# A change to a kernel

A Trainium2 kernel in raw Bass. Each change is traced through the code before it is run; then its result is given, and at the end why.

## The inputs

The reference program's inputs, by name, type and shape:

~~~text
x: float32 [1250, 1024]
src: int32 [20000]
dst: int32 [20000]
edge_weight: float32 [20000]
L0_gnn_qmask: float32 [50, 60, 2]
L0_gnn_W1: float32 [1024, 512]
L0_gnn_b1: float32 [512]
L0_gnn_gate_w: float32 [4, 1024, 1]
L0_gnn_gate_b: float32 [4, 1]
L1_gnn_bias: float32 [1024]
L2_gnn_W: float32 [1024, 1024]
L2_gnn_b: float32 [1024]
L3_gnn_W: float32 [1024, 1024]
L3_gnn_a: float32 [1, 2048]
~~~

## The kernel

This version passes the check below. Parts that the changes do not touch are left out, as marked.

~~~python
from contextlib import ExitStack
import concourse.bass as bass
from concourse import mybir
ALU = mybir.AluOpType
ACT = mybir.ActivationFunctionType
AX_X = mybir.AxisListType.X
F32 = mybir.dt.float32
F32R = mybir.dt.float32r
BF16 = mybir.dt.bfloat16
F16 = mybir.dt.float16
I32 = mybir.dt.int32
I16 = mybir.dt.int16
P = 128
D = 1024
# ... lines 15 to 18 left out
T = -(-N // P)
NP = T * P
KT = D // P
WT_TILES = KT
WIN = 32
QW = P // WIN
WINDOWS = T * QW
CHUNKS = 5
# ... lines 27 to 30 left out
HALF = NP // 2
HT = T // 2
BANK = 512
GRP = 2
GROUPS = T // GRP
GC = GRP * P
# ... lines 37 to 48 left out
def build_program(nc, x, src, dst, edge_weight, w1, b1, gate_w, gate_b, bias1, w2, b2, w3, att, out):
# ... lines 50 to 55 left out
    R_X = R_C + T * NP * 2
# ... lines 57 to 68 left out
    def sem(name):
        return ctx.enter_context(nc.semaphore(name))
    def sems(name, n):
        return [sem(f"{name}{i}") for i in range(n)]
    ps = ctx.enter_context(nc.psum_tensor("ps", [P, 8 * BANK], F32))
    x1_dram = nc.dram_tensor("x_after_0", (NP, D), F32).ap()
    x2_dram = nc.dram_tensor("x_after_1", (NP, D), F32).ap()
    x3_dram = nc.dram_tensor("x_after_2", (NP, D), F32).ap()
    count_dram = nc.dram_tensor("count_rows", (NP, NP), I16).ap()
    wt_dram = nc.dram_tensor("weight_rows", (NP, D), F32).ap()
    xin = [at(f"xin{b}", [P, D], F32, R_X + b * 4 * KIB) for b in range(2)]
    xres = [at(f"xres{b}", [P, D], F32, R_X + (8 + 4 * b) * KIB) for b in range(2)]
# ... lines 81 to 85 left out
    wt_raw = at("wt_raw", [P, KT, D], F32, R_W + 32 * KIB)
    wt_hi = at("wt_hi", [P, KT, D], F32R, R_W)
    wt_lo = at("wt_lo", [P, KT, D], F32R, R_W + 32 * KIB)
    w_raw = at("w_raw", [P, KT, D], F32, R_Y + 32 * KIB)
    w_hi = at("w_hi", [P, KT, D], F32R, R_Y)
    w_lo = at("w_lo", [P, KT, D], F32R, R_Y + 32 * KIB)
# ... lines 92 to 97 left out
    PIECE = HALF * 4
# ... lines 99 to 101 left out
    mask = [at(f"mask{k}", [P, HALF], F32, piece[2 * k]) for k in range(SLOTS)]
    mask_lo = [at(f"mask_lo{k}", [P, HALF], F32R, piece[2 * k]) for k in range(SLOTS)]
    mask_hi = [at(f"mask_hi{k}", [P, HALF], F32R, piece[2 * k + 1]) for k in range(SLOTS)]
    y_all = at("y_all", [P, T, 2, D], F32R, R_Y + 64 * KIB)
# ... lines 106 to 109 left out
    att_all = [at(f"att_all{n}", [P, D], F32, R_X + (8 + 4 * n) * KIB) for n in range(2)]
# ... lines 111 to 116 left out
    al_all = at("al_all", [P, NP], F32, R_X)
    e_part = at("e_part", [P, GC], F32, R_X + 5 * KIB)
    e_sum = at("e_sum", [P, GC], F32, R_X + 6 * KIB)
    gat_sums = [at(f"gat_sums{j}", [P, D], F32, R_Y + (32 + 4 * j) * KIB) for j in range(GRP)]
    elu_neg = [at(f"elu_neg{j}", [P, D], F32, R_Y + (40 + 4 * j) * KIB) for j in range(GRP)]
    countT = at("countT", [P, T, NP], I16, R_C)
    count = at("count", [P, T, NP], I16, R_C)
# ... lines 124 to 132 left out
    ident_r = build("ident_r", [P, P], F32R)
    onehot = [[build(f"onehot{c}_{j}", [P, NP], BF16) for j in range(QW)] for c in range(2)]
    onehot += [[at(f"onehot{c}_{j}", [P, NP], BF16, R_Y + 20 * KIB + ((c - 2) * QW + j) * NP * 2) for j in range(QW)]
               for c in range(2, CHUNKS)]
    sel = [build(f"sel{b}", [P, 4, QW * CHUNKS, WIN], BF16) for b in range(2)]
    iota_f = build("iota_f", [P, NP], F32)
    iota_h = build("iota_h", [P, NP], F16)
    count_f = [build(f"count_f{b}", [P, NP], F32) for b in range(2)]
    count_r = [nc.alloc_sbuf_tensor_at(f"count_r{b}", [P, NP], F32R, offset=o[0] + (b - 2) * NP * 4) for b in range(2)]
    count_row = [build(f"count_row{b}", [P, NP], I16) for b in range(2)]
    weight_row = [build(f"weight_row{b}", [P, D], F32) for b in range(2)]
# ... lines 144 to 152 left out
    ones = small("ones", [P, P], F32)
# ... lines 154 to 166 left out
    captured = small("captured", [P, 1], F32)
# ... lines 168 to 174 left out
    rden = small("rden", [P, GRP, 2], F32)
    row_all = small("row_all", [P, D], F32)
# ... lines 177 to 218 left out
    onehot_used = sems("onehot_used", CHUNKS)
    counts_ready = sem("counts_ready")
    counts_copied = sem("counts_copied")
    weights_copied = sem("weights_copied")
    count_transposed = sems("count_transposed", 2)
# ... lines 224 to 226 left out
    weights_stored = sems("weights_stored", 2)
    captured_ready = sem("captured_ready")
    captured_summed = sem("captured_summed")
# ... lines 230 to 265 left out
    low_chain = sem("low_chain")
    low_ready = sem("low_ready")
    low_used = sem("low_used")
    agg_ready = sem("agg_ready")
    agg_read = sem("agg_read")
    agg_chain = sem("agg_chain")
    agg_landed = sems("agg_landed", 2)
    agg_stored = sems("agg_stored", 2)
    b2_landed = sem("b2_landed")
    bias1_landed = sem("bias1_landed")
    att_landed = sem("att_landed")
    count_landed = sem("count_landed")
    al_chain = sem("al_chain")
    al_ready = sem("al_ready")
    al_spread = sem("al_spread")
    e_summed = sem("e_summed")
    al_all_ready = sem("al_all_ready")
    logit_ready = sem("logit_ready")
    leaky_ready = sem("leaky_ready")
    exp_ready = sem("exp_ready")
    att_e_ready = sem("att_e_ready")
    att_hi_ready = sem("att_hi_ready")
    att_lo_ready = sem("att_lo_ready")
    att_used = sem("att_used")
    gat_ready = sem("gat_ready")
    gat_read = sem("gat_read")
    den_taken = sem("den_taken")
    elu_added = sem("elu_added")
    gat_pos_ready = sem("gat_pos_ready")
    gat_chain = sem("gat_chain")
    gat_neg_ready = sem("gat_neg_ready")
    gat_exp_ready = sem("gat_exp_ready")
    gat_landed = sems("gat_landed", 2)
    gat_added = sem("gat_added")
    gat_stored = sems("gat_stored", 2)
    al_copied = sem("al_copied")
# ... lines 302 to 314 stand in the diff
        if isinstance(i, int) and i < T - WT_TILES:
            return i if b == 0 else WT_TILES + i
        return 2 * i + b - (T - WT_TILES)
    def has_weights(i, b):
        return not isinstance(i, int) or built_tile(i, b) < WT_TILES
    def weight_slot(i, b):
        return i if isinstance(i, int) and i < T - WT_TILES else b
    def split_act(act, d, ks):
        for k in ks:
            if k % 2 == 0:
                act.wait_ge(w_landed[k // 2], 16 * (d.n + 1))
            nc.scalar.activation(W_HI[d.n][:, k, :], W_RAW[d.n][:, k, :], ACT.Copy).then_inc(w_hi_ready, 1)
    def split_dve(dve, d, ks):
        for k in ks:
            dve.wait_ge(w_hi_ready, KT * d.n + k + 1)
            nc.vector.tensor_tensor(W_LO[d.n][:, k, :], W_RAW[d.n][:, k, :], W_HI[d.n][:, k, :].bitcast(F32),
                                    ALU.subtract).then_inc(w_lo_ready, 1)
    def stats_dve(dve, d, i, b):
        t = 2 * i + b
        dve.wait_ge(xin_landed[b], 16 * d.pairs(i + 1))
        for half in range(2):
            nc.vector.bn_stats(stats[b][:, half, :], xin[b][:, half * 512:(half + 1) * 512]).then_inc(ln_chain, 1)
        settled(dve, ln_chain, LN_STEPS * d.tiles(t) + 2)
        nc.vector.bn_aggr(mv[b][:, :], stats[b][:, :, :].rearrange("p a s -> p (a s)")).then_inc(ln_chain, 1)
        dve.wait_ge(ln_chain, LN_STEPS * d.tiles(t) + 3)
        nc.vector.tensor_scalar(ln[b][:, 0:1], mv[b][:, 1:2], EPS_LN, None, ALU.add).then_inc(var_ready, 1)
    def scale_dve(dve, d, i, b):
        t = 2 * i + b
        ve, root, r0, q, c, scale = (ln[b][:, j:j + 1] for j in range(6))
        dve.wait_ge(root_ready, d.tiles(t + 1))
        nc.vector.reciprocal(r0, root).then_inc(ln_chain, 1)
        dve.wait_ge(ln_chain, LN_STEPS * d.tiles(t) + 4)
        nc.vector.scalar_tensor_tensor(q, r0, r0, ve, ALU.mult, ALU.mult).then_inc(ln_chain, 1)
        dve.wait_ge(ln_chain, LN_STEPS * d.tiles(t) + 5)
        nc.vector.tensor_scalar(c, q, -0.5, 1.5, ALU.mult, ALU.add).then_inc(ln_chain, 1)
        dve.wait_ge(ln_chain, LN_STEPS * d.tiles(t) + 6)
# ... lines 351 to 360 left out
    def transposed_act(act, d, i, b):
        t = 2 * i + b
        act.wait_ge(h_transposed[b], d.pairs(i + 1))
        nc.scalar.activation(hT_hi[b][:, :, :].rearrange("p k m -> p (k m)"), TRANSPOSED,
                             ACT.Copy).then_inc(hT_hi_ready, 1)
    def transposed_dve(dve, d, i, b):
        t = 2 * i + b
        dve.wait_ge(hT_hi_ready, d.tiles(t + 1))
        nc.vector.tensor_tensor(hT_lo[b][:, :, :].rearrange("p k m -> p (k m)"), TRANSPOSED,
                                hT_hi[b][:, :, :].rearrange("p k m -> p (k m)").bitcast(F32),
                                ALU.subtract).then_inc(hT_lo_ready, 1)
    def transpose_pe(pe, d, i, b):
# ... lines 373 to 375 left out
        for k in range(KT):
            last = nc.tensor.transpose(TRANSPOSED[:, k * P:(k + 1) * P], xin[b][:, k * P:(k + 1) * P], ident[:, :])
        last.then_inc(h_transposed[b], 1)
    def product_pe(pe, d, i, b, first, transpose_next):
        t = 2 * i + b
        hi, lo = W_HI[d.n], W_LO[d.n]
        pe.wait_ge(hT_lo_ready, d.tiles(t + 1))
        pe.wait_ge(product_read[b], d.pairs(i))
        for k in range(KT):
# ... lines 385 to 388 left out
            for left, rights in ((hT_hi[b], (hi, lo)), (hT_lo[b], (hi,))):
                for half in range(NHALF[d.n]):
                    for right in rights:
                        last = nc.tensor.matmul(PRODUCT[d.n][b][:, half * BANK:(half + 1) * BANK], left[:, k, :],
                                                right[:, k, half * BANK:(half + 1) * BANK],
                                                start=(k == 0 and left is hT_hi[b] and right is hi),
                                                stop=(k == KT - 1 and left is hT_lo[b]))
        last.then_inc(product_ready[b], 1)
    def dense_pe(pe, d, nxt=None, free=None, late=None, aside=None):
# ... lines 398 to 410 left out
        with pe.Fori(begin, HT - 1) as i:
# ... lines 412 to 415 left out
    def dense_dve(dve, d, finish, nxt=None, late=None, asides=None):
# ... lines 417 to 437 left out
        with dve.Fori(begin, HT - 1) as i:
# ... lines 439 to 454 left out
    def dense_act(act, d, finish, nxt=None, late=None):
# ... lines 456 to 462 left out
        with act.Fori(0, HT - 1) as i:
# ... lines 464 to 494 left out
    def _(sp):
# ... lines 496 to 502 left out
        with sp.Fori(1, HT - 1) as i:
# ... lines 504 to 527 left out
        for i in range(1, T - WT_TILES + 1):
            for b in range(2):
                load_next_edges(i, b, built_tile(i - 1, b) if has_weights(i - 1, b) else None)
        with sp.Fori(T - WT_TILES + 1, HT) as i:
# ... lines 532 to 535 left out
        with sp.If(whole == 0):
            sp.sem_inc(gen_stored, 1)
            with sp.Fori(0, T) as a:
                with sp.Fori(0, GENERAL_CHUNKS) as c:
# ... lines 540 to 546 left out
                sp.dma_start(wt_dram[rows(a), :], weight_row[0][:, :]).then_inc(gen_stored, 16)
                settled(sp, gen_stored, 32 * (a + 1) + 1)
        for b in range(2):
            sp.wait_ge(weights_stored[b], 16 * WT_TILES // 2)
# ... lines 551 to 553 left out
        with sp.Fori(0, GATES - 1) as r:
# ... lines 555 to 574 left out
        with sp.Fori(0, HT) as i:
# ... lines 576 to 596 left out
        sp.wait_ge(agg_read, 2 * GRP + T)
        with sp.Fori(2, HT) as i:
# ... lines 599 to 611 left out
        with sp.Fori(0, HT - 1) as i:
# ... lines 613 to 622 left out
    def _(pool):
        nc.gpsimd.memset(ones[:, :], 1.0).then_inc(consts_done, 1)
        nc.gpsimd.memset(zeros[:, :], 0.0).then_inc(consts_done, 1)
        pool.wait_ge(consts_done, 1)
        nc.gpsimd.affine_select(out=ident[:, :], in_=ones[:, :], pattern=[[-1, P]], compare_op=ALU.is_equal, fill=0.0,
# ... lines 628 to 630 left out
        nc.gpsimd.tensor_copy(ident_r[:, :], ident[:, :]).then_inc(consts_done, 1)
        nc.gpsimd.iota(firsts[:, :], [[WIN, WINDOWS]], base=0, channel_multiplier=0,
# ... lines 633 to 635 left out
        nc.gpsimd.iota(iota_f[:, :], [[1, NP]], base=0, channel_multiplier=0,
# ... lines 637 to 640 left out
        def first_half(i, b, n):
            if not isinstance(i, int) or i > 0:
                settled(pool, stored[b], 16 * d.pairs(i))
            pool.dma_start(xres[b][0:n, 0:HID], x[bass.ds((2 * i + b) * P, n), 0:HID]).then_inc(res_landed[b], 16)
            settled(pool, res_landed[b], 16 * d.pairs(i + 1))
            settled(pool, product_read[b], d.pairs(i + 1))
            nc.gpsimd.tensor_tensor(xres[b][:, 0:HID], xres[b][:, 0:HID], g[:, bass.ds(2 * i + b, 1), :].rearrange("p a n -> p (a n)"),
                                    ALU.add).then_inc(res_added, 1)
            settled(pool, res_added, d.tiles(2 * i + b + 1))
            pool.dma_start(x1_dram[rows(2 * i + b), 0:HID], xres[b][:, 0:HID]).then_inc(stored[b], 16)
        first_half(0, 0, P)
        first_half(0, 1, P)
        with pool.Fori(1, HT - 1) as i:
            first_half(i, 0, P)
            first_half(i, 1, P)
        def weight_parts(i, b):
            a = built_tile(i, b)
            settled(pool, ends_landed[b], 16 * 3 * QW * (i + 1))
            whole, rest, part = ew[b], ew_rest[b], ew_part[b]
            nc.gpsimd.tensor_copy(part[:, 0, :], whole[:, :]).then_inc(parts_chain, 1)
            settled(pool, parts_chain, SEL_PARTS * a + 1)
            nc.gpsimd.tensor_tensor(rest[:, 0, :], whole[:, :], part[:, 0, :], ALU.subtract).then_inc(parts_chain, 1)
            settled(pool, parts_chain, SEL_PARTS * a + 2)
            nc.gpsimd.tensor_copy(part[:, 1, :], rest[:, 0, :]).then_inc(parts_chain, 1)
            settled(pool, parts_chain, SEL_PARTS * a + 3)
            nc.gpsimd.tensor_tensor(rest[:, 1, :], rest[:, 0, :], part[:, 1, :], ALU.subtract).then_inc(parts_chain, 1)
            settled(pool, parts_chain, SEL_PARTS * a + 4)
            nc.gpsimd.tensor_copy(part[:, 2, :], rest[:, 1, :]).then_inc(parts_chain, 1)
            settled(pool, parts_chain, SEL_PARTS * a + 5)
            settled(pool, sel_ready, 2 * i + b + 1)
            for k in range(3):
                last = nc.gpsimd.tensor_tensor(sel[b][:, 1 + k, :, :], sel[b][:, 0, :, :],
                                               part[:, k, :].unsqueeze(2).to_broadcast([P, QW * CHUNKS, WIN]), ALU.mult)
            last.then_inc(wsel_ready, 1)
        weight_parts(0, 0)
        first_half(HT - 1, 0, P)
# ... lines 677 to 682 stand in the diff
            settled(pool, count_row_ready, n + 1)
            pool.dma_start(count_dram[rows(a), :], count_row[b][:, :]).then_inc(count_stored[b], 16)
            if has_weights(i, b):
                w = weight_slot(i, b)
                settled(pool, weights_copied, a + 1)
                pool.dma_start(wt_dram[rows(a), :], weight_row[w][:, :]).then_inc(weights_stored[w], 16)
        for i in range(T - WT_TILES):
            weight_parts(i + 1, 0)
            store_rows(i, 0)
            store_rows(i, 1)
        with pool.Fori(T - WT_TILES, HT - 1) as i:
            weight_parts(i, 1)
            store_rows(i, 0)
            weight_parts(i + 1, 0)
            store_rows(i, 1)
        weight_parts(HT - 1, 1)
        store_rows(HT - 1, 0)
        store_rows(HT - 1, 1, last=True)
        first_half(HT - 1, 1, N - (T - 1) * P)
        pool.wait_ge(complete_ready, 1)
        whole = pool.value_load(complete[0:1, 0:1], min_val=0, max_val=1)
        with pool.If(whole == 0):
            for b in range(2):
                pool.wait_ge(count_stored[b], 16 * HT)
            with pool.Fori(0, T) as a:
                settled(pool, gen_copied, 2 * (a + 1) + 1)
                nc.gpsimd.tensor_copy(count_row[0][:, :], count_f[0][:, :]).then_inc(gen_row_ready, 1)
        pool.sem_inc(built, 1)
        half = [xres[c % 2][:, c // 2 * HID:(c // 2 + 1) * HID] for c in range(4)]
        def load_half(t):
            n = min(P, N - t * P)
            pool.dma_start(half[t % 4][0:n, :], x[t * P:t * P + n, HID:D]).then_inc(half_landed[t % 4], 16)
        for b in range(2):
            pool.wait_ge(stored[b], 16 * d.pairs(HT))
        for t in range(4):
            load_half(t)
        for t in range(T):
# ... lines 720 to 723 left out
            pool.dma_start(x1_dram[t * P:(t + 1) * P, HID:D], half[t % 4]).then_inc(half_stored[t % 2], 16)
# ... lines 725 to 740 left out
            load1(0, b)
        with pool.Fori(0, HT - 1) as i:
            for b in range(2):
                store1(i, b)
                load1(i + 1, b)
        store1(HT - 1, 0)
        store1(HT - 1, 1)
        def load2(i, b):
            pool.dma_start(xres[b][:, :], x2_dram[rows(2 * i + b), :]).then_inc(agg_landed[b], 16)
        def store2(i, b):
            settled(pool, agg_read, 2 * GRP + 2 * i + b + 1)
            pool.dma_start(x3_dram[rows(2 * i + b), :], xres[b][:, :]).then_inc(agg_stored[b], 16)
            settled(pool, agg_stored[b], 16 * (i + 1))
        load2(0, 0)
        load2(0, 1)
        with pool.Fori(0, HT - 1) as i:
            for b in range(2):
                store2(i, b)
                load2(i + 1, b)
        for b in range(2):
            store2(HT - 1, b)
            pool.dma_start(att_all[b][:, :], att[0, b * D:(b + 1) * D].partition_broadcast(P)).then_inc(att_landed, 16)
        def sum_e(grp, s, first):
            n = T * grp + s
            settled(pool, att_e_ready, n + 1)
            if not first or s > 0:
                settled(pool, e_summed, n)
            if s == 0:
                nc.gpsimd.tensor_copy(e_part[:, :], att_e[s][:, :]).then_inc(e_summed, 1)
            elif s < T - 1:
                nc.gpsimd.tensor_tensor(e_part[:, :], e_part[:, :], att_e[s][:, :], ALU.add).then_inc(e_summed, 1)
            else:
                if not first:
                    settled(pool, gat_ready, GRP * grp)
                nc.gpsimd.tensor_tensor(e_sum[:, :], e_part[:, :], att_e[s][:, :], ALU.add).then_inc(e_summed, 1)
        for s in range(T):
            sum_e(0, s, True)
# ... lines 778 to 793 stand in the diff
        def take_rows(i, b, last=False):
            n, a = 2 * i + b, built_tile(i, b)
            act.wait_ge(count_transposed[b], i)
            if has_weights(i, b):
                act.wait_ge(counts_ready, a + 1)
            else:
                act.wait_ge(onehot_used[CHUNKS - 1], n + 1)
            nc.scalar.activation(count_r[b][:, :], COUNTS, ACT.Copy,
                                 accum_out=deg[:, bass.ds(a, 1)]).then_inc(counts_copied, 1)
            if has_weights(i, b) and not last:
                w = weight_slot(i, b)
                act.wait_ge(onehot_used[CHUNKS - 1], n + 1)
                if not isinstance(i, int) or i >= T - WT_TILES:
                    act.wait_ge(weights_stored[w], 16 * (i - (T - WT_TILES) // 2))
                nc.scalar.activation(weight_row[w][:, :], WEIGHTS, ACT.Copy).then_inc(weights_copied, 1)
            if not last:
                act.wait_ge(counts_copied, n + 1)
                act.wait_ge(count_stored[b], 16 * i)
                nc.scalar.activation(count_row[b][:, :], count_r[b][:, :].bitcast(F32), ACT.Copy).then_inc(count_row_ready, 1)
            act.wait_ge(count_transposed[b], i + 1)
            nc.scalar.activation(countT[:, :, bass.ds(a * P, P)], COUNT_T.rearrange("p (s n) -> p s n", n=P),
                                 ACT.Copy).then_inc(countT_ready, 1)
        for i in range(T - WT_TILES):
            for b in range(2):
                take_rows(i, b)
        with act.Fori(T - WT_TILES, HT - 1) as i:
            for b in range(2):
                take_rows(i, b)
        take_rows(HT - 1, 0)
        take_rows(HT - 1, 1, last=True)
        act.wait_ge(complete_ready, 1)
        whole = act.value_load(complete[0:1, 0:1], min_val=0, max_val=1)
        with act.If(whole == 0):
            act.wait_ge(count_row_ready, T)
            for b in range(2):
                act.wait_ge(weights_stored[b], 16 * WT_TILES // 2)
            act.sem_inc(gen_copied, 1)
            act.sem_inc(gen_countT_ready, 1)
            with act.Fori(0, T) as a:
                act.wait_ge(gen_summed, a + 1)
                act.wait_ge(gen_stored, 32 * a + 1)
                nc.scalar.activation(count_f[0][:, :], COUNTS, ACT.Copy,
                                     accum_out=deg[:, bass.ds(a, 1)]).then_inc(gen_copied, 1)
                nc.scalar.activation(weight_row[0][:, :], WEIGHTS, ACT.Copy).then_inc(gen_copied, 1)
                act.wait_ge(gen_transposed, a + 1)
                nc.scalar.activation(countT[:, :, bass.ds(a * P, P)], COUNT_T.rearrange("p (s n) -> p s n", n=P),
                                     ACT.Copy).then_inc(gen_countT_ready, 1)
            act.wait_ge(gen_countT_ready, T + 1)
        act.sem_inc(built, 1)
# ... lines 843 to 848 left out
        def tanh(q, r, h, s):
# ... lines 850 to 855 left out
            nc.scalar.activation(mask[k][:, :], U_ALL, ACT.Tanh, bias=v[:, s:s + 1]).then_inc(tanh_ready, 1)
# ... lines 857 to 860 left out
        def half_act(q, r, h, split, last=False):
# ... lines 862 to 902 left out
        with act.Fori(0, GATES - 1) as r:
# ... lines 904 to 908 left out
        def y_act(d, i, b):
            t = 2 * i + b
            act.wait_ge(product_ready[b], d.pairs(i + 1))
            if d.n == 2:
                nc.scalar.activation(y_all[:, bass.ds(t, 1), 0, :].rearrange("p a n -> p (a n)"), PRODUCT[d.n][b], ACT.Identity,
                                     scale=dis[:, 1, bass.ds(t, 1)]).then_inc(y_hi_ready, 1)
            else:
                nc.scalar.activation(y_all[:, bass.ds(t, 1), 0, :].rearrange("p a n -> p (a n)"), PRODUCT[d.n][b],
# ... lines 917 to 932 left out
        with act.Fori(2, GROUPS - 1) as grp:
# ... lines 934 to 947 left out
        ALL = slice(0, D)
        def gat_take(m, j, cols=ALL, first=True):
            act.wait_ge(gat_ready, m + 1)
            if first:
                nc.scalar.activation(rden[:, j, 0:1], DEN[j][:, 0:1], ACT.Copy).then_inc(den_taken, 1)
            nc.scalar.activation(gat_sums[j][:, cols], AGG[j][:, cols], ACT.Copy).then_inc(gat_read, 1)
# ... lines 954 to 958 left out
        def attention_act(grp, steps, first, last):
            for s in steps:
# ... lines 961 to 965 left out
                if first and s == HT + 2:
                    act.wait_ge(al_spread, 2)
                    nc.scalar.activation(al_all[:, AL_FIRST * P:NP], TRANSPOSED[:, 0:NP - AL_FIRST * P],
                                         ACT.Copy).then_inc(al_all_ready, 1)
                if not first and s == 2:
                    for j in range(GRP):
                        gat_take(GRP * (grp - 1) + j, j)
                if not first and s in (5, 6):
                    elu_act(GRP * (grp - 1) + s - 5, s - 5)
        def attention_start():
            act.wait_ge(al_spread, 1)
            nc.scalar.activation(al_all[:, 0:AL_FIRST * P], TRANSPOSED, ACT.Copy).then_inc(al_all_ready, 1)
# ... lines 978 to 981 left out
        with act.Fori(1, GROUPS - 1) as grp:
# ... lines 983 to 991 left out
    def _(dve):
        dve.wait_ge(consts_done, 5)
        d0 = dense[0]
        def x1(i, b):
# ... lines 996 to 1000 left out
            nc.vector.tensor_tensor(g[:, bass.ds(2 * i + b, 1), :].rearrange("p a n -> p (a n)"), PRODUCT[0][b][:, 0:HID],
                                    b1_all[:, :], ALU.add).then_inc(product_read[b], 1)
        def select(i, b):
            a = 2 * i + b
            dve.wait_ge(ends_landed[b], 16 * 3 * QW * (i + 1))
            if not isinstance(i, int) or i > 0:
                dve.wait_ge(onehot_used[CHUNKS - 1], a - 1)
            nc.vector.tensor_copy(ends[b][:, :, :], ends_raw[b][:, :, :]).then_inc(ends_ready, 1)
            dve.wait_ge(ends_ready, a + 1)
            nc.vector.tensor_tensor(
                sel[b][:, 0, :, :].rearrange("p (j c) i -> p j c i", c=CHUNKS),
                ends[b][:, 1, :].rearrange("p (j c) -> p j c", c=CHUNKS).unsqueeze(3).to_broadcast([P, QW, CHUNKS, WIN]),
                iota_f[:, bass.ds(built_tile(i, b) * P, P)].rearrange("p (j i) -> p j i", i=WIN).unsqueeze(2).to_broadcast([P, QW, CHUNKS, WIN]),
                ALU.is_equal).then_inc(sel_ready, 1)
        def onehots(i, b, nxt, chunks=range(CHUNKS), behind=None):
            for c in chunks:
                dve.wait_ge(onehot_used[c], 2 * i + b)
# ... lines 1018 to 1031 left out
                                    firsts[0:EP, :].unsqueeze(1).to_broadcast([EP, n, WINDOWS]),
                                    ALU.is_lt).then_inc(below_ready, 1)
        def window_starts():
            dve.wait_ge(below_summed, 1)
            nc.vector.tensor_reduce(below_n[0:1, :], ps[0:1, 0:DG * WINDOWS].rearrange("p (c w) -> p w c", w=WINDOWS), AX_X,
                                    ALU.add).then_inc(below_chain, 1)
            dve.wait_ge(below_chain, 1)
            nc.vector.tensor_scalar(starts[0:1, :], below_n[0:1, :], float(E - CAP), None, ALU.min).then_inc(starts_ready, 1)
        def first_selections():
            onehots(0, 0, None, range(2))
        dense_dve(dve, d0, x1, asides=[lambda q=q: edges_below(q) for q in range(4)] + [window_starts], late=first_selections)
        onehots(0, 0, (0, 1), range(2, CHUNKS))
        onehots(0, 1, (1, 0))
        onehots(1, 0, (1, 1))
        onehots(1, 1, (2, 0))
        with dve.Fori(T - WT_TILES, HT - 2) as i:
            onehots(i, 0, (i, 1))
            onehots(i, 1, (i + 1, 0))
        def gates(t, count):
            if not isinstance(count, int) or count > 0:
                dve.wait_ge(gates_ready, count)
            nc.vector.tensor_tensor_reduce(gate_scratch[:, :], g[:, t, :], gw[:, 0:HID], 1.0, 0.0, ALU.mult, ALU.add,
                                           u[:, t:t + 1]).then_inc(u_ready, 1)
            dve.wait_ge(u_ready, count + 1)
            nc.vector.tensor_tensor_reduce(gate_scratch[:, :], g[:, t, :], gw[:, HID:2 * HID], 1.0, gb_col[:, 0:1], ALU.mult, ALU.add,
                                           v[:, t:t + 1]).then_inc(gates_ready, 1)
        def g_rest(t, done):
            dve.wait_ge(g_hi_ready, done + 1)
            nc.vector.scalar_tensor_tensor(g_lo[:, t, :], g[:, t, :], dis[:, 0, t:t + 1], g_hi[:, t, :].bitcast(F32),
                                           ALU.mult, ALU.subtract).then_inc(g_lo_ready, 1)
        dve.wait_ge(gw_landed, 16)
        nc.vector.tensor_copy(gb_col[:, :], gb[:, 0:1]).then_inc(gb_chain, 1)
        dve.wait_ge(gb_chain, 1)
        onehots(HT - 2, 0, (HT - 2, 1), behind=lambda c: gates(c, c))
        onehots(HT - 2, 1, (HT - 1, 0))
        onehots(HT - 1, 0, (HT - 1, 1))
# ... lines 1068 to 1076 stand in the diff
        whole = dve.value_load(complete[0:1, 0:1], min_val=0, max_val=1)
        with dve.If(whole == 0):
            dsel = sel[0][:, :, :, :].rearrange("p k a i -> p k (a i)").rearrange("p k (c m) -> p k c m", m=P)
            STEPS = 8
            with dve.Fori(0, T) as a:
                with dve.Fori(0, GENERAL_CHUNKS) as c:
                    n = a * GENERAL_CHUNKS + c
                    dve.wait_ge(gen_landed, 48 * (n + 1))
                    dve.wait_ge(gen_used, n + 1)
                    nc.vector.tensor_copy(ends[0][0:EP, :, 0:CHUNKS], ends_raw[0][0:EP, :, 0:CHUNKS]).then_inc(gen_chain, 1)
                    nc.vector.tensor_copy(ew_part[0][0:EP, 0, 0:CHUNKS], ew[0][0:EP, 0:CHUNKS]).then_inc(gen_chain, 1)
                    dve.wait_ge(gen_chain, STEPS * n + 2)
                    nc.vector.tensor_tensor(ew_rest[0][0:EP, 0, 0:CHUNKS], ew[0][0:EP, 0:CHUNKS], ew_part[0][0:EP, 0, 0:CHUNKS],
                                            ALU.subtract).then_inc(gen_chain, 1)
                    dve.wait_ge(gen_chain, STEPS * n + 3)
                    nc.vector.tensor_copy(ew_part[0][0:EP, 1, 0:CHUNKS], ew_rest[0][0:EP, 0, 0:CHUNKS]).then_inc(gen_chain, 1)
                    dve.wait_ge(gen_chain, STEPS * n + 4)
                    nc.vector.tensor_tensor(ew_rest[0][0:EP, 1, 0:CHUNKS], ew_rest[0][0:EP, 0, 0:CHUNKS], ew_part[0][0:EP, 1, 0:CHUNKS],
                                            ALU.subtract).then_inc(gen_chain, 1)
                    dve.wait_ge(gen_chain, STEPS * n + 5)
                    nc.vector.tensor_copy(ew_part[0][0:EP, 2, 0:CHUNKS], ew_rest[0][0:EP, 1, 0:CHUNKS]).then_inc(gen_chain, 1)
                    nc.vector.tensor_tensor(
                        dsel[0:EP, 0], ends[0][0:EP, 1, 0:CHUNKS].unsqueeze(2).to_broadcast([EP, CHUNKS, P]),
                        iota_f[0:EP, bass.ds(a * P, P)].unsqueeze(1).to_broadcast([EP, CHUNKS, P]),
                        ALU.is_equal).then_inc(gen_chain, 1)
                    dve.wait_ge(gen_chain, STEPS * n + 7)
                    for k in range(3):
                        last = nc.vector.tensor_tensor(dsel[0:EP, 1 + k], dsel[0:EP, 0],
                                                       ew_part[0][0:EP, k, 0:CHUNKS].unsqueeze(2).to_broadcast([EP, CHUNKS, P]),
                                                       ALU.mult)
                    last.then_inc(gen_chain, 1)
                    for q in range(CHUNKS):
                        last = nc.vector.tensor_scalar(onehot[q // QW][q % QW][0:EP, :], iota_h[0:EP, :], ends[0][0:EP, 0, q:q + 1],
                                                       None, ALU.is_equal)
                    last.then_inc(gen_ready, 1)
            dve.wait_ge(gen_copied, 2 * T + 1)
# ... lines 1113 to 1126 left out
        def mask_of(q, h, s):
            k = s % SLOTS
            dve.wait_ge(tanh_ready, T * q + s + 1)
            nc.vector.tensor_tensor(mask[k][:, :], mask[k][:, :], countT[:, s, h * HALF:(h + 1) * HALF], ALU.mult).then_inc(mask_ready, 1)
# ... lines 1131 to 1134 left out
        def take_sums(q, h):
            for dd in range(HT):
# ... lines 1137 to 1141 left out
                nc.vector.scalar_tensor_tensor(g[:, t, :], SUMS[dd], dis[:, 0, t:t + 1], g[:, t, :],
                                               ALU.mult, ALU.add).then_inc(sum_read, 1)
        def half_dve(q, h, nxt, last=False):
# ... lines 1145 to 1193 left out
        with dve.Fori(0, GATES - 1) as r:
# ... lines 1195 to 1200 left out
        def residual(i, b):
            dve.wait_ge(res_landed[b], 16 * d1.pairs(i + 1))
            dve.wait_ge(product_ready[b], d1.pairs(i + 1))
            nc.vector.tensor_tensor(xres[b][:, :], PRODUCT[1][b], xres[b][:, :], ALU.add).then_inc(product_read[b], 1)
        dense_dve(dve, d1, residual, dense[2])
        d2 = dense[2]
        def y_rest(i, b):
            t = 2 * i + b
            dve.wait_ge(y_hi_ready, t + 1)
            nc.vector.scalar_tensor_tensor(y_all[:, bass.ds(t, 1), 1, :].rearrange("p a n -> p (a n)"), PRODUCT[2][b], dis[:, 1, bass.ds(t, 1)],
# ... lines 1211 to 1217 left out
        def gcn_out(grp, j):
            t = GRP * grp + j
            sums = AGG2[grp % 2][j]
# ... lines 1221 to 1228 left out
        def low_counts(grp):
            with dve.If(whole == 0):
                with dve.Fori(0, T) as s:
# ... lines 1232 to 1239 left out
        dve.sem_inc(agg_read, 2 * GRP)
        for grp in range(GROUPS):
# ... lines 1242 to 1249 left out
            for j in range(GRP):
                gcn_out(grp, j)
        d3 = dense[3]
        def scores(i, b):
# ... lines 1254 to 1256 left out
            nc.vector.tensor_tensor_reduce(row_all[:, :], PRODUCT[3][b], att_all[0][:, :], 1.0, 0.0, ALU.mult, ALU.add,
                                           al_col[b][:, 0:1]).then_inc(al_chain, 1)
            dve.wait_ge(al_chain, 2 * t + 1)
            nc.vector.tensor_tensor_reduce(row_all[:, :], PRODUCT[3][b], att_all[1][:, :], 1.0, 0.0, ALU.mult, ALU.add,
                                           al_col[b][:, 1:2]).then_inc(al_chain, 1)
            nc.vector.tensor_tensor(y_all[:, bass.ds(t, 1), 1, :].rearrange("p a n -> p (a n)"), PRODUCT[3][b],
# ... lines 1263 to 1281 left out
        ALL = slice(0, D)
# ... lines 1283 to 1300 left out
        def attention_dve(grp, steps, first, last):
            for s in steps:
# ... lines 1303 to 1311 left out
                    att_of(grp + 1, 0)
                att_rest(grp, s)
                if not first and s == 4:
                    for j in range(GRP):
                        elu_start(GRP * (grp - 1) + j, j)
                if not first and s in (7, 8):
                    elu_end(GRP * (grp - 1) + s - 7, grp - 1, s - 7)
        def attention_start():
            dve.wait_ge(al_ready, AL_FIRST)
            dve.wait_ge(count_landed, 16 * HT)
            dve.wait_ge(al_all_ready, 1)
            logits(0, 0)
            logits(0, 1)
            att_of(0, 0)
            attention_dve(0, range(EARLY), True, False)
        dense_dve(dve, d3, scores, late=attention_start)
        dve.wait_ge(al_ready, T)
        attention_dve(0, range(EARLY, T), True, False)
        with dve.Fori(1, GROUPS - 1) as grp:
            attention_dve(grp, range(T), False, False)
        attention_dve(GROUPS - 1, range(T), False, True)
        elu_start(T - 2, 0)
        elu_end(T - 2, GROUPS - 1, 0)
        for half in range(2):
            cols = slice(half * HID, (half + 1) * HID)
            elu_start(T - 1 + half, 1, cols, half == 0)
            elu_end(T - 1 + half, GROUPS - 1, 1, cols)
    @block.tensor
    def _(pe):
        pe.wait_ge(consts_done, 5)
        def sum_below():
            pe.wait_ge(below_ready, 4)
            for c in range(0, EC, DG):
                last = nc.tensor.matmul(ps[0:1, 0:DG * WINDOWS], ones_h[0:EP, 0:1], below[0:EP, c:c + DG, :].rearrange("p c w -> p (c w)"),
                                        start=(c == 0), stop=(c == EC - DG))
            last.then_inc(below_summed, 1)
# ... lines 1348 to 1354 stand in the diff
            for c in range(CHUNKS):
# ... lines 1356 to 1389 stand in the diff
            pe.sem_inc(gen_used, 1)
            dsel = sel[0][:, :, :, :].rearrange("p k a i -> p k (a i)").rearrange("p k (c m) -> p k c m", m=P)
            with pe.Fori(0, T) as a:
                pe.wait_ge(gen_copied, 2 * a + 1)
                for part, blocks in ((COUNTS, BLOCKS), (WEIGHTS, BLOCKS[:2])):
                    for lo, hi in blocks:
                        nc.tensor.matmul(part[:, lo:hi], zeros[:, :], iota_h[:, lo:hi], start=True, stop=False, skip_group_check=True)
                with pe.Fori(0, GENERAL_CHUNKS) as c:
                    n = a * GENERAL_CHUNKS + c
                    pe.wait_ge(gen_ready, n + 1)
                    for q in range(CHUNKS):
                        right = onehot[q // QW][q % QW]
                        for lo, hi in BLOCKS:
                            last = nc.tensor.matmul(COUNTS[:, lo:hi], dsel[0:EP, 0, q, :], right[0:EP, lo:hi], start=False, stop=False, skip_group_check=True)
                        for lo, hi in BLOCKS[:2]:
                            for k in range(3):
                                last = nc.tensor.matmul(WEIGHTS[:, lo:hi], dsel[0:EP, 1 + k, q, :], right[0:EP, lo:hi], start=False, stop=False, skip_group_check=True)
                    last.then_inc(gen_used, 1)
                for part, blocks in ((COUNTS, BLOCKS), (WEIGHTS, BLOCKS[:2])):
                    for lo, hi in blocks:
                        last = nc.tensor.matmul(part[:, lo:hi], zeros[:, :], iota_h[:, lo:hi], start=False, stop=True, skip_group_check=True)
                last.then_inc(gen_summed, 1)
                pe.wait_ge(gen_copied, 2 * a + 2)
                pe.wait_ge(gen_countT_ready, a + 1)
                for s in range(T):
                    last = nc.tensor.transpose(COUNT_T[:, s * P:(s + 1) * P], count_f[0][:, s * P:(s + 1) * P], ident[:, :])
                last.then_inc(gen_transposed, 1)
            pe.wait_ge(gen_copied, 2 * T + 1)
            pe.wait_ge(gen_countT_ready, T + 1)
        pe.sem_inc(built, 1)
        def is_first(q):
            return isinstance(q, int) and q == 0
        def is_last(q):
            return isinstance(q, int) and q == 2 * GATES - 1
        def spread_u(q, h):
            pe.wait_ge(u_ready, HT * q + HT)
            pe.wait_ge(tanh_ready, 2 * HT * q)
            for dd in range(HT):
                last = nc.tensor.matmul(U_ALL[:, dd * P:(dd + 1) * P], u[:, h * HT + dd:h * HT + dd + 1].to_broadcast([P, P]), ident[:, :],
                                        start=True, stop=True)
            last.then_inc(u_spread, 1)
        def half_pe(q, r, h):
            for s in range(T):
# ... lines 1433 to 1441 left out
                for dd in range(HT):
# ... lines 1443 to 1445 left out
                    nc.tensor.matmul(SUMS[dd], mask_hi[k][:, cols], g_hi[:, s, :], start=(s == 0), stop=False)
                    nc.tensor.matmul(SUMS[dd], mask_hi[k][:, cols], g_lo[:, s, :], start=False, stop=False)
                    last = nc.tensor.matmul(SUMS[dd], mask_lo[k][:, cols], g_hi[:, s, :], start=False, stop=(s == T - 1))
# ... lines 1449 to 1454 left out
        with pe.Fori(0, GATES - 1) as r:
# ... lines 1456 to 1460 left out
        def low_pe(grp, sums):
            with pe.If(whole == 0):
                with pe.Fori(0, T) as s:
                    pe.wait_ge(low_ready, T * grp + s + 1)
                    for j in range(GRP):
                        for n in range(2):
                            for part in range(2):
                                last = nc.tensor.matmul(
                                    sums[j][:, n * BANK:(n + 1) * BANK], low[:, j * P:(j + 1) * P],
                                    y_all[:, bass.ds(s, 1), part, n * BANK:(n + 1) * BANK].rearrange("p a n -> p (a n)"),
# ... lines 1471 to 1473 left out
        def gcn_pe(grp, sums, ring=cnt2):
            for s in range(T):
# ... lines 1476 to 1482 left out
                for j in range(GRP):
                    if s == 0:
                        pe.wait_ge(agg_read, GRP * grp + j + 1)
                        pe.wait_ge(product_read[0], dense[2].pairs(HT))
                    left = ring[k][:, j * P:(j + 1) * P]
                    for n in range(2):
                        out_n = sums[j][:, n * BANK:(n + 1) * BANK]
                        nc.tensor.matmul(out_n, left, y_hi[s][:, n * BANK:(n + 1) * BANK], start=(s == 0), stop=False)
                        last = nc.tensor.matmul(out_n, left, y_lo[s][:, n * BANK:(n + 1) * BANK], start=False, stop=(s == T - 1))
# ... lines 1492 to 1494 left out
        with pe.Fori(0, GROUPS // 2) as i:
            gcn_pe(2 * i, AGG2[0])
            gcn_pe(2 * i + 1, AGG2[1])
        gcn_pe(GROUPS - 1, AGG2[0], cnt2_last)
        def spread_al(tiles):
            pe.wait_ge(al_copied, tiles[-1] + 1)
            for t in tiles:
                last = nc.tensor.matmul(TRANSPOSED[:, (t - tiles[0]) * P:(t - tiles[0] + 1) * P],
                                        al[:, t:t + 1].to_broadcast([P, P]), ident[:, :], start=True, stop=True)
            last.then_inc(al_spread, 1)
        dense_pe(pe, dense[3], free=lambda b: pe.wait_ge(agg_read, 2 * GRP + T - GRP * (1 - b)), late=lambda: spread_al(range(AL_FIRST)))
        def gat_step(s, j, ns):
            cols = slice(j * P, (j + 1) * P)
            for left, rights in ((att_hi[s][:, cols], (y_hi[s], y_lo[s])), (att_lo[s][:, cols], (y_hi[s],))):
                for n in ns:
                    for right in rights:
                        last = nc.tensor.matmul(AGG[j][:, n * BANK:(n + 1) * BANK], left, right[:, n * BANK:(n + 1) * BANK],
# ... lines 1512 to 1514 left out
        def row_sums(j):
            return nc.tensor.matmul(DEN[j], e_sum[:, j * P:(j + 1) * P], ones[:, 0:2], start=True, stop=True)
        def gat_pe(grp, first):
            for s in range(T):
# ... lines 1519 to 1524 left out
                for j in range(GRP):
                    if s == 0 and not first:
                        pe.wait_ge(gat_read, GRP * grp - GRP + j + 1)
                    last = gat_step(s, j, range(2))
                    if j == GRP - 1:
# ... lines 1530 to 1533 left out
        with pe.Fori(1, GROUPS - 1) as grp:
            gat_pe(grp, False)
        for s in range(T):
            pe.wait_ge(att_lo_ready, T * (GROUPS - 1) + s + 1)
            if s == 0:
                pe.wait_ge(gat_read, T - GRP)
# ... lines 1540 to 1549 left out
def kernel(**inputs):
# ... lines 1551 to 1559 left out
    out = nc.dram_tensor("out_x", (N, D), F32, kind="ExternalOutput").ap()
# ... lines 1561 to 1563 left out
~~~

## The check

Each version is built for the chip and then run in the instruction-level simulator with its race detector on. The run must end, and the outputs must be finite and agree with the reference within bounds. A version can fail by a data race, a semaphore race, a deadlock, NaN or inf, wrong values, a read of memory that it has not written, or a refusal by the build. The simulator fills memory that was never written with NaN and refuses most reads of bytes that still belong to an earlier tile. The race detector takes semaphore waits and drains, with what follows from them, as order. Queue order serves between TensorE's matmuls and transposes, except in the row-tile case below; on another engine it does not order a compute instruction's write after an earlier compute instruction's read, whatever the distance. It also counts as data races, when nothing orders them, two engines on one PSUM bank and 32-partition quadrant, reads included; two matmuls from different row tiles of one tiling mode into one bank and quadrant; and two Pool instructions in which different Q7 cores both read or both write the same 16 partitions, the cores being counted from each operand's start partition. A wait on an engine's compute instruction covers its earlier compute instructions. Most reads of SBUF or PSUM bytes last written under another tensor's name are refused, padding included.

## Change 1, to the kernel above

~~~diff
--- before.py
+++ after.py
@@ -302,13 +302,23 @@
     gb_chain = sem("gb_chain")
     settles = sem("settles")
     block = ctx.enter_context(nc.Block())
+    TRANSPOSED = ps[:, 6 * BANK:8 * BANK]
+    PRODUCTS = [ps[:, (2 + 2 * b) * BANK:(4 + 2 * b) * BANK] for b in range(2)]
+    PRODUCT = [PRODUCTS, PRODUCTS, PRODUCTS, PRODUCTS[::-1]]
+    COUNTS = ps[:, 0:NP]
+    WEIGHTS = ps[:, 3 * BANK:3 * BANK + D]
+    COUNT_T_R = ps[:, 5 * BANK:5 * BANK + NP].bitcast(F32R)
+    COUNT_T = ps[:, 5 * BANK:5 * BANK + NP]
+    BLOCKS = [(0, BANK), (BANK, 2 * BANK), (2 * BANK, NP)]
+    SUMS = [ps[:, k * BANK:(k + 1) * BANK] for k in range(HT)]
+    U_ALL = ps[:, HT * BANK:HT * BANK + HALF]
+    AGG2 = [[ps[:, (4 * c + 2 * j) * BANK:(4 * c + 2 * j + 2) * BANK] for j in range(GRP)] for c in range(2)]
+    AGG = [ps[:, 4 * j * BANK:(4 * j + 2) * BANK] for j in range(GRP)]
+    DEN = [ps[:, (2 + j) * BANK:(2 + j) * BANK + 2] for j in range(GRP)]
     NHALF = [1, 2, 2, 2]
     W_RAW = [w1_raw, wt_raw, w_raw, w_raw]
     W_HI = [w1_hi, wt_hi, w_hi, w_hi]
     W_LO = [w1_lo, wt_lo, w_lo, w_lo]
-    TRANSPOSED = ps[:, 6 * BANK:8 * BANK]
-    PRODUCTS = [ps[:, (2 + 2 * b) * BANK:(4 + 2 * b) * BANK] for b in range(2)]
-    PRODUCT = [PRODUCTS, PRODUCTS, PRODUCTS, PRODUCTS[::-1]]
     def rows(t):
         return bass.ds(t * P, P)
     def built_tile(i, b):
@@ -677,6 +687,9 @@
         def store_rows(i, b, last=False):
             n, a = 2 * i + b, built_tile(i, b)
             if last:
+                pool.wait_ge(onehot_used[CHUNKS - 1], n + 1)
+                pool.wait_ge(weights_stored[b], 16 * (WT_TILES // 2 - 1))
+                nc.gpsimd.tensor_copy(weight_row[b][:, :], WEIGHTS).then_inc(weights_copied, 1)
                 pool.wait_ge(counts_copied, n + 1)
                 pool.wait_ge(count_stored[b], 16 * i)
                 nc.gpsimd.tensor_copy(count_row[b][:, :], count_r[b][:, :].bitcast(F32)).then_inc(count_row_ready, 1)
@@ -778,16 +791,6 @@
         with pool.Fori(1, GROUPS) as grp:
             for s in range(T):
                 sum_e(grp, s, False)
-    COUNTS = ps[:, 0:NP]
-    WEIGHTS = ps[:, 3 * BANK:3 * BANK + D]
-    COUNT_T_R = ps[:, 5 * BANK:5 * BANK + NP].bitcast(F32R)
-    COUNT_T = ps[:, 5 * BANK:5 * BANK + NP]
-    BLOCKS = [(0, BANK), (BANK, 2 * BANK), (2 * BANK, NP)]
-    SUMS = [ps[:, k * BANK:(k + 1) * BANK] for k in range(HT)]
-    U_ALL = ps[:, HT * BANK:HT * BANK + HALF]
-    AGG2 = [[ps[:, (4 * c + 2 * j) * BANK:(4 * c + 2 * j + 2) * BANK] for j in range(GRP)] for c in range(2)]
-    AGG = [ps[:, 4 * j * BANK:(4 * j + 2) * BANK] for j in range(GRP)]
-    DEN = [ps[:, (2 + j) * BANK:(2 + j) * BANK + 2] for j in range(GRP)]
     @block.scalar
     def _(act):
         dense_act(act, dense[0], lambda i, b: None)
@@ -1068,9 +1071,6 @@
         onehots(HT - 1, 1, None)
         dve.wait_ge(counts_copied, T)
         nc.vector.reduce_sum(captured[:, :], deg[:, :], AX_X).then_inc(captured_ready, 1)
-        dve.wait_ge(onehot_used[CHUNKS - 1], T)
-        dve.wait_ge(weights_stored[1], 16 * (WT_TILES // 2 - 1))
-        nc.vector.tensor_copy(weight_row[1][:, :], WEIGHTS).then_inc(weights_copied, 1)
         dve.wait_ge(captured_summed, 1)
         nc.vector.tensor_scalar(complete[:, :], ps[:, 0:1], float(E), None, ALU.is_equal).then_inc(complete_ready, 1)
         dve.wait_ge(complete_ready, 1)
@@ -1348,7 +1348,7 @@
         dense_pe(pe, dense[0], aside=sum_below)
         for b in range(2):
             pe.wait_ge(product_read[b], dense[0].pairs(HT))
-        def rows_pe(i, b):
+        def rows_pe(i, b, last=False):
             n, a = 2 * i + b, built_tile(i, b)
             pe.wait_ge(sel_ready, n + 1)
             pe.wait_ge(counts_copied, n)
@@ -1356,34 +1356,37 @@
                 pe.wait_ge(onehot_ready, CHUNKS * n + c + 1)
                 for lo, hi in BLOCKS:
                     for j in range(QW):
-                        last = nc.tensor.matmul(COUNTS[j * WIN:(j + 1) * WIN, lo:hi], sel[b][:, 0, j * CHUNKS + c, :],
+                        product = nc.tensor.matmul(COUNTS[j * WIN:(j + 1) * WIN, lo:hi], sel[b][:, 0, j * CHUNKS + c, :],
                                                 onehot[c][j][:, lo:hi], start=(c == 0), stop=(c == CHUNKS - 1))
                 if has_weights(i, b):
                     if c == CHUNKS - 1:
-                        last.then_inc(counts_ready, 1)
+                        product.then_inc(counts_ready, 1)
                     if c == 0:
                         pe.wait_ge(wsel_ready, a + 1)
                         pe.wait_ge(weights_copied, a)
                     for lo, hi in BLOCKS[:2]:
                         for k in range(3):
                             for j in range(QW):
-                                last = nc.tensor.matmul(WEIGHTS[j * WIN:(j + 1) * WIN, lo:hi], sel[b][:, 1 + k, j * CHUNKS + c, :],
+                                product = nc.tensor.matmul(WEIGHTS[j * WIN:(j + 1) * WIN, lo:hi], sel[b][:, 1 + k, j * CHUNKS + c, :],
                                                         onehot[c][j][:, lo:hi], start=(c == 0 and k == 0),
                                                         stop=(c == CHUNKS - 1 and k == 2))
-                last.then_inc(onehot_used[c], 1)
+                product.then_inc(onehot_used[c], 1)
             pe.wait_ge(counts_copied, n + 1)
+            if last:
+                pe.wait_ge(captured_ready, 1)
+                nc.tensor.matmul(ps[:, 0:1], ones[:, :], captured[:, :], start=True, stop=True).then_inc(captured_summed, 1)
             pe.wait_ge(countT_ready, n)
             for s in range(T):
-                last = nc.tensor.transpose(COUNT_T_R[:, s * P:(s + 1) * P], count_r[b][:, s * P:(s + 1) * P], ident_r[:, :])
-            last.then_inc(count_transposed[b], 1)
+                product = nc.tensor.transpose(COUNT_T_R[:, s * P:(s + 1) * P], count_r[b][:, s * P:(s + 1) * P], ident_r[:, :])
+            product.then_inc(count_transposed[b], 1)
         for i in range(T - WT_TILES):
             for b in range(2):
                 rows_pe(i, b)
-        with pe.Fori(T - WT_TILES, HT) as i:
+        with pe.Fori(T - WT_TILES, HT - 1) as i:
             for b in range(2):
                 rows_pe(i, b)
-        pe.wait_ge(captured_ready, 1)
-        nc.tensor.matmul(ps[:, 0:1], ones[:, :], captured[:, :], start=True, stop=True).then_inc(captured_summed, 1)
+        rows_pe(HT - 1, 0)
+        rows_pe(HT - 1, 1, last=True)
         pe.wait_ge(complete_ready, 1)
         whole = pe.value_load(complete[0:1, 0:1], min_val=0, max_val=1)
         with pe.If(whole == 0):
~~~

### Trace

1. The hunks, in the diff's order.
 - Hunk 1 moves the PSUM views (TRANSPOSED, PRODUCTS, PRODUCT, COUNTS, WEIGHTS, COUNT_T and others) up before the engine blocks. The expressions are the same.
 - Hunk 2, in the Pool block's `store_rows`: for `last`, Pool now waits on `onehot_used[CHUNKS - 1]` and `weights_stored[b]`, then runs `nc.gpsimd.tensor_copy(weight_row[b][:, :], WEIGHTS)` and increments `weights_copied`.
 - Hunk 3 removes the old place of the views, between the Pool and scalar blocks.
 - Hunk 4, on the Vector engine, removes the same copy of WEIGHTS into `weight_row[1]` with its two waits.
 - Hunk 5 gives `rows_pe` a `last` argument and renames the inner variable `last` to `product`.
 - Hunk 6 shortens the TensorE loop to HT - 1, peels both tiles of the last pair, and moves the `captured` matmul into the last `rows_pe`, between the wait on `counts_copied` and the transposes.

2. Hunks 1 and 3: are names bound before use? The views need `ps`, `BANK`, `NP`, `D`, `HT`, `HALF`, `GRP` and `F32R`. All are bound at module level, or by `ps = ctx.enter_context(...)` well above `block = ...`. `HALF`, `HT` and `GRP` stand in the constants. The Pool body uses WEIGHTS in `store_rows`, and Pool's block is written before the old place of the view, so the move up is what makes the name available. `DEN` uses `GRP`; no order problem exists. This closes.

3. Hunk 2, the operand. `WEIGHTS = ps[:, 3 * BANK:3 * BANK + D]`, with `ps = ctx.enter_context(nc.psum_tensor("ps", [P, 8 * BANK], F32))`. So the source of the Pool copy is PSUM banks 3 and 4, 128 partitions, 1024 fp32. The destination `weight_row[1]` is SBUF. Is a PSUM source legal for a Pool instruction? The Trainium skill, in its PSUM page, states that GpSimd cannot touch PSUM at all: it has no PSUM read or write port, and any GpSimd operation with a PSUM operand fails the compiler back end's verifier. The rule covers reads, and `tensor_copy` here reads PSUM. Does any other Pool instruction in the printed code read `ps`? `count_row` is copied from `count_r`, an SBUF tensor; the `tensor_tensor` in `first_half` reads `xres` and `g`; the sel products read `sel` and `part`; `sum_e` reads `att_e` and `e_part`. None takes a PSUM view, so this is a new kind of access, and it is emitted unconditionally by `store_rows(HT - 1, 1, last=True)`. The build meets it whatever the data is.

4. Hunk 2, the waits, taken as if the operand were legal. T is 2·HT, and WT_TILES = KT = 1024/128 = 8. For the last call, i = HT - 1, b = 1, n = 2·HT - 1 = T - 1, so `onehot_used[CHUNKS - 1]` is awaited at T, the same value as the removed line. `weights_stored[b]` at 16·(8/2 - 1) = 48 is also the removed value for slot 1. `built_tile(HT-1, 1)` is 2·HT - 2 + 1 - (T - 8) = 7, under 8, so `has_weights` holds, `weight_slot` is 1, and `settled(pool, weights_copied, a + 1)` waits for 8. The copy supplies the eighth increment; the scalar engine skips it with `not last`. Counts agree.

5. Hunk 4: waits that left the Vector engine. The removed `dve.wait_ge(onehot_used[CHUNKS - 1], T)` and the wait on `weights_stored[1]` guarded only the removed copy among the printed lines. The Vector engine still waits for `counts_copied` at T, then `captured_summed`, then reads `ps[:, 0:1]`. Does the write of `complete` need more? `complete_ready` follows the read of column 0 in bank 0. The matmul that wrote it increments `captured_summed`. That read is ordered.

6. Hunk 5: the rename. Every inner assignment in `rows_pe` becomes `product`, and `.then_inc` follows it on `counts_ready`, `onehot_used[c]` and `count_transposed[b]`. With `last` as parameter default False, the old spelling would have overwritten it; the new one does not. At c = 4 with weights, `counts_ready` is attached to the last COUNTS matmul before the weights matmuls, and `product` is then reassigned before `onehot_used[4]`. So no instruction takes a wrong increment.

7. Hunk 6: trips. The loop now runs from T - 8 to HT - 2, then two static calls with i = HT - 1, so the sum of trips stays HT - (T - 8) pairs. For static i, `pe.wait_ge(weights_copied, a)` takes 6 and 7; `wsel_ready` takes 7 and 8. `has_weights` for a non-integer i returns True; with static i it evaluates `built_tile` < 8, giving 6 and 7, so it also holds.

8. Hunk 6: the moved matmul. Order on the last tile: wait `counts_copied` ≥ T, wait `captured_ready` ≥ 1, matmul into `ps[:, 0:1]`, then transposes into banks 5 to 7. `captured_ready` comes from the Vector engine after `counts_copied` at T, which the scalar engine's copy of COUNTS raises without needing the transposes. So could a cycle form? Scalar then waits for `count_transposed[1]`, which needs the matmul, which needs the Vector reduction, which needs `deg`; none needs the transposes. No cycle. The matmul overwrites column 0 of bank 0 of COUNTS after the scalar engine has read it, under `counts_copied` ≥ T. Pool's copy of `count_r` reads SBUF. The general branch rebuilds COUNTS with its own start. The Pool copy of `WEIGHTS` reads banks 3 and 4, while the matmul writes bank 0 and the transposes write from bank 5, so banks stay apart.

9. Pool progress: the copy stands before `pool.wait_ge(counts_copied, n + 1)`. `onehot_used[4]` at T comes from matmuls that need `weights_copied` ≥ 7, and that is given by earlier scalar copies. The stored count 48 for slot 1 comes from Pool's earlier DMAs, so nothing earlier depends on this copy.

10. Weighing. Names, semaphore values, loop trips and the moved matmul all close. One fault stands: a GpSimd `tensor_copy` whose input is a PSUM view, which the engine cannot reach and the verifier rejects. It is certain on every schedule, and a refusal comes before any race or numeric result could show. The forecast is that the build refuses the kernel over the Pool instruction's PSUM operand.

Verdict before the run: the build refuses it (chance of passing: 3 in 100).

### Result

The version was refused by the build.

~~~text
ValueError: I-1499 (InstTensorCopy): ins[0], tensor 'ps', is in PSUM, which the Pool engine (nc.gpsimd) cannot read or write, and the compiler refuses it. Issue this instruction on nc.vector or nc.scalar, or give it a tensor in SBUF
  line 1564, in kernel: build_program(nc, *args, out)
  line 632, in build_program: @block.gpsimd
  line 713, in _: store_rows(HT - 1, 1, last=True)
  line 692, in store_rows: nc.gpsimd.tensor_copy(weight_row[b][:, :], WEIGHTS).then_inc(weights_copied, 1)
~~~

## Trying a fix

Step 3 already found this fault: the refused InstTensorCopy at line 692 is the last tile's Pool copy, and its ins[0], tensor 'ps', is WEIGHTS. The copy belongs in `take_rows` on the scalar engine, which reads PSUM and keeps Vector free of it, as the change intended.

~~~diff
--- before.py
+++ after.py
@@ -688,7 +688,4 @@
             n, a = 2 * i + b, built_tile(i, b)
             if last:
-                pool.wait_ge(onehot_used[CHUNKS - 1], n + 1)
-                pool.wait_ge(weights_stored[b], 16 * (WT_TILES // 2 - 1))
-                nc.gpsimd.tensor_copy(weight_row[b][:, :], WEIGHTS).then_inc(weights_copied, 1)
                 pool.wait_ge(counts_copied, n + 1)
                 pool.wait_ge(count_stored[b], 16 * i)
@@ -804,5 +801,5 @@
             nc.scalar.activation(count_r[b][:, :], COUNTS, ACT.Copy,
                                  accum_out=deg[:, bass.ds(a, 1)]).then_inc(counts_copied, 1)
-            if has_weights(i, b) and not last:
+            if has_weights(i, b):
                 w = weight_slot(i, b)
                 act.wait_ge(onehot_used[CHUNKS - 1], n + 1)
~~~

Pool no longer names a PSUM view. The scalar copy supplies the eighth `weights_copied` after `onehot_used[4]` at T and, with T likely 10, `weights_stored[1]` at 48. The new risk is that `complete_ready` no longer covers the read of banks 3 and 4; the later TensorE writes there should follow `tanh_ready`, or in the general branch `gen_copied`, both behind the copy. Left-out waits and the moved matmul leave a small doubt. Chance of passing: 88 in 100.

The patched version passed the check.

The pass confirms that the copy may stand on the scalar engine and that its waits suffice in the simulator; the patched version was not run on a chip. The patch cures the fault and keeps Vector free of the copy, but gives up its place on Pool. The value 48 holds whatever `T` is: 16 · (HT - 1 - (T - 8) // 2) with T = 2 · HT. That later writes follow `tanh_ready` rests partly on left-out lines.

## Why change 1 failed

The deciding rule is that the Pool engine can neither read nor write PSUM; the message says so, and so does the Trainium skill's PSUM page. Before the change the Vector engine, which may read PSUM, did this copy, and the scalar engine, which may too, copied `WEIGHTS` for the earlier tiles.

On a chip. The build refuses this version, so no program exists and nothing reaches a chip.

The trace in hindsight. The forecast was right, and step 3 decided it. Steps 1 and 6 misplace one edit: "Hunk 5: the rename" is false, since hunk 5 only adds `last=False` to `rows_pe` and the renamed lines stand in hunk 6. These counts hold on recount: tile 7 for the last call, 48 for `weights_stored[1]`, eight `weights_copied` increments, matmul waits of 6 and 7. The patched version keeps the moved `captured` matmul and the peeled pair, so its pass supports the closures of steps 6 to 8. The two Pool waits that the change added before its copy, weighed in steps 4 and 9, went out with the copy, and no version shown here that built ran them.

To carry over. When a copy is moved from one engine to another, trace each operand's name back to its allocation and check that the new engine can reach that memory; a Pool instruction cannot take a PSUM view, however well its waits and counts agree.
